# A change to a kernel

A Trainium2 kernel in raw Bass. Each change is traced through the code before it is run; then its result is given, and at the end why.

## The inputs

From the reference program:

~~~python
kernel_name = 'mk_gnn_preln_d2_gnn_r64_2385e5'
~~~

The reference program's inputs, by name, type and shape:

~~~text
x: float32 [50000, 96]
src: int32 [12500]
dst: int32 [12500]
edge_attr_96: float32 [12500, 96]
L0_gnn_W_self: float32 [96, 96]
L0_gnn_W_neigh: float32 [96, 96]
L0_gnn_b: float32 [96]
L1_gnn_W_edge: float32 [96, 96]
L1_gnn_b_edge: float32 [96]
L1_gnn_eps: float32 []
L1_gnn_W1: float32 [96, 96]
L1_gnn_b1: float32 [96]
L1_gnn_W2: float32 [96, 96]
L1_gnn_b2: float32 [96]
~~~

## The kernel

This version passes the check below. Parts that the changes do not touch are left out, as marked.

~~~python
from collections import Counter
from contextlib import ExitStack, contextmanager
import numpy as np
import concourse.bass as bass
from concourse import mybir
N_NODES = 50000
N_EDGES = 12500
H = 96
LN_EPS = 1e-5
P = 128
LAST_ACT = range(5)
RING = 4
ACT_TILES = ((), (), (0, 1), (2, 3), (4, 5), (6, 7))
OWN_TILES = (8, 9)
HALF = 5
UNIT = 2 * HALF
COLS = HALF * P
K1 = H + 1
PAIRS = -(-N_NODES // (UNIT * P))
ROWS = N_NODES // (P * UNIT) * UNIT
SLOTS = -(-N_EDGES // (UNIT * P)) * UNIT * P
ETILES = SLOTS // P
EUNITS = ETILES // UNIT
CHUNKS = 2 * EUNITS
FULL_ROWS = N_EDGES // P
REST = N_EDGES - FULL_ROWS * P
MAP_ROWS = 80
BIG = 1 << 17
f32, bf16, i32 = mybir.dt.float32, mybir.dt.bfloat16, mybir.dt.int32
ALU = mybir.AluOpType
ACT = mybir.ActivationFunctionType
class Tally:
    def __init__(self):
        self.base, self.now, self.per, self.i = Counter(), Counter(), {}, None
    def at(self, name, k=1):
        fixed = self.base[name] + self.now[name] + k
        if self.i is None or not self.per.get(name):
            return fixed
        return self.i * self.per[name] + fixed
    def take(self, name, n=1):
        value = self.at(name)
        self.now[name] += n
        return value
    @contextmanager
    def loop(self, engine, times, per):
        self.base.update(self.now)
        self.now.clear()
        with engine.Fori(0, times) as i:
            self.i, self.per = i, per
            yield i
            for name, n in self.now.items():
                assert n == per.get(name, 0), (name, n, per.get(name))
        self.i, self.per = None, {}
        self.now.clear()
        for name, n in per.items():
            self.base[name] += n * times
LN_TICKS = 12
RSQRT_MAGIC = float(0x5F1FFFF9 - (1 << 22) - (1 << 30))
RSQRT_K, RSQRT_C = 0.703952253, 0.703952253 * 2.38924456
N1_LAST = 2 * PAIRS
F2_LAST = 2 * PAIRS
SIDES = 2 * EUNITS
def build(nc, x, src, dst, edge_attr, w_self, w_neigh, b_self, w_edge, b_edge, eps, w1, b1, w2, b2, out):
    slot_of_node = nc.dram_tensor("slot_of_node", (N_NODES, 1), i32, kind="Internal").ap()
    x_slots = nc.dram_tensor("x_slots", (2 * EUNITS, P, UNIT * H), f32, kind="Internal").ap()
    table = [nc.dram_tensor(f"neigh_table{l}", (SLOTS, H), f32, kind="Internal").ap() for l in range(3)]
    edge_rows = nc.dram_tensor("edge_rows", (SLOTS, H), f32, kind="Internal").ap()
    cont_rows = nc.dram_tensor("cont_rows", (SLOTS,), bf16, kind="Internal").ap()
    with ExitStack() as ctx:
        def sb(name, shape, dt=f32):
            return ctx.enter_context(nc.sbuf_tensor(name, shape, dt))
        def sem(name):
            return ctx.enter_context(nc.semaphore(name))
        ident = sb("ident", [P, P])
        w_raw = sb("w_raw", [H, 5, H])
        WS = sb("WS", [K1, K1])
        WN = sb("WN", [K1, K1])
        WE = sb("WE", [K1, H])
        W1 = sb("W1", [K1, H])
        W1S = sb("W1S", [K1, H])
        W2 = sb("W2", [K1, H])
# ... lines 82 to 93 left out
        R = sb("R", [P, RING, UNIT, H])
        z1 = sb("z1", [P, UNIT, K1])
# ... lines 96 to 99 left out
        ga = sb("ga", [K1, COLS])
        gb = sb("gb", [K1, COLS])
# ... lines 102 to 104 left out
        G = sb("G", [P, 2, HALF, H])
        T = sb("T", [P, 2, HALF, H])
        S = sb("S", [K1, 2, COLS])
# ... lines 108 to 115 left out
        F = {f"F{k}": ctx.enter_context(nc.psum_tensor(f"F{k}", [P, 1024], f32)) for k in range(3)}
        Nb = {f"N{k}": ctx.enter_context(nc.psum_tensor(f"N{k}", [P, 512], f32)) for k in range(2)}
        full = {k: sem(f"{k}_full") for k in (*F, *Nb)}
        done = {k: sem(f"{k}_done") for k in (*F, *Nb)}
        z_full = {k: sem(f"{k}_full") for k in ("z1", "z2")}
# ... lines 121 to 123 left out
        x_in = [sem(f"x_in{b}") for b in range(RING)]
# ... lines 125 to 138 left out
        t_full = sem("t_full")
        t_out = [sem(f"t_out{u}") for u in range(2)]
# ... lines 141 to 160 left out
        def node_rows(t, pair):
            own = t[0:P * ROWS, :].rearrange("(p r) f -> p r f", p=P)
            return own[:, bass.ds(pair * UNIT, UNIT), :]
        def last_rows(t):
            return t[N_NODES - P * UNIT:N_NODES, :].rearrange("(p r) f -> p r f", p=P)
        def slot_rows(t, chunk):
            return t[bass.ds(chunk * COLS, COLS), :].rearrange("(t p) f -> p t f", p=P)
        block = ctx.enter_context(nc.Block())
        @block.sync
        def _(sp):
            t = Tally()
            for n, w in enumerate((w_self, w_neigh, w_edge, w1, w2)):
                sp.dma_start(w_raw[:, n, :], w).then_inc(loaded_w, 16)
            sp.dma_start(R[:, 0], node_rows(x, 0)).then_inc(x_in[0], 16)
            sp.wait_ge(consts_dve, 1)
            cut = FULL_ROWS * P
# ... lines 177 to 183 left out
            for q in range(1, RING):
                sp.dma_start(R[:, q], node_rows(x, q)).then_inc(x_in[q], 16)
            sp.wait_ge(consts_dve, 3)
            for m, b in ((WS, b_self), (WE, b_edge), (W1, b1), (W1S, b1), (W2, b2)):
# ... lines 188 to 198 left out
            sp.dma_start(same[:, 1:SLOTS], cont_rows[0:SLOTS - 1].rearrange("(a e) -> a e", a=1)
                         .broadcast_to([K1, SLOTS - 1])).then_inc(same_ready, 16)
            def nodes(i, k, load=True, sage=True, last=False, slots=False):
                if load:
                    sp.wait_ge(y_out[k], 16 * (i + 1))
                    rows = last_rows(x) if last else node_rows(x, 4 * i + 4 + k)
                    sp.dma_start(R[:, k], rows).then_inc(x_in[k], 16)
                t.take("N1", int(sage))
                sp.wait_ge(done["N1"], t.take("N1") + 1)
                b = (k + 1) % RING
                if last and not load:
                    for j in range(RING):
                        sp.wait_ge(y_out[j], 16 * (PAIRS // RING - (j == b)))
                rows = last_rows(out) if last and not load else node_rows(out, 4 * i + 1 + k)
                sp.dma_start(rows, R[:, b]).then_inc(y_out[b], 16)
                if slots:
                    u = k % 2
                    sp.wait_ge(xg_in[u], 16 * UNIT * (2 * i + k // 2 + 1))
                    sp.dma_start(x_slots[bass.ds(4 * i + k, 1), :, :].rearrange("a p c -> (a p) c"),
                                 xg[:, u].rearrange("p t f -> p (t f)")).then_inc(xg_out[u], 16)
            t.take("N1")
            nodes(-1, 3, load=False)
            TURNS = PAIRS // RING - 1
            with t.loop(sp, SIDES // RING, {"N1": 8}) as i:
                for k in range(RING):
                    nodes(i, k, slots=True)
            with t.loop(sp, TURNS - 1 - SIDES // RING, {"N1": 8}) as i:
                for k in range(RING):
                    nodes(i + SIDES // RING, k)
            for k in range(RING):
                nodes(TURNS - 1, k, last=k == RING - 1)
            nodes(TURNS, 0, load=False)
            nodes(TURNS, 1, load=False)
            nodes(TURNS, 2, load=False, sage=False, last=True)
            for l in range(3):
                with t.loop(sp, EUNITS, {"T": 2}) as i:
                    for u in range(2):
                        sp.wait_ge(t_full, t.take("T"))
                        sp.dma_start(slot_rows(table[l], 2 * i + u), T[:, u]).then_inc(t_out[u], 16)
            sp.wait_ge(t_out[0], 16 * 3 * EUNITS)
            sp.wait_ge(t_out[1], 16 * 3 * EUNITS)
            sp.wait_ge(xg_out[0], 16 * EUNITS)
            sp.wait_ge(xg_out[1], 16 * EUNITS)
            sp.wait_ge(edges_copied, 32)
            def last_loads(turn, u, n1=None):
                if n1 is not None:
                    sp.wait_ge(done["N1"], n1)
                for k, j in ((0, turn), (1, turn + EUNITS)):
                    sp.dma_start(xg[:, u, k * HALF:(k + 1) * HALF, :].rearrange("p t f -> p (t f)"),
                                 x_slots[bass.ds(j, 1), :, u * HALF * H:(u + 1) * HALF * H]
                                 .rearrange("a p c -> (a p) c")).then_inc(e_in[u], 16)
                sp.dma_start(T[:, u], slot_rows(table[2], 2 * turn + u)).then_inc(e_in[u], 16)
                if n1 is not None:
                    sp.wait_ge(full["F2"], F2_LAST + 1 + 2 * (2 * turn + u - 2))
                sp.dma_start(er[:, u], slot_rows(edge_rows, 2 * turn + u)).then_inc(e_in[u], 16)
            last_loads(0, 0)
            last_loads(0, 1)
# ... lines 256 to 263 left out
        def _(pool):
# ... lines 265 to 273 left out
            def order():
                pool.sem_inc(pool_order, 1)
            def copy_indices(to, of):
                pool.tensor_copy(to, of).then_inc(idx_copied, 1)
                pool.wait_ge(idx_copied, t.take("copy"))
                order()
            def map_unit(unit, u, first):
                if not first:
                    pool.wait_ge(map_in[u], 16 * UNIT * t.at("map", 0))
                    order()
                copy_indices(ering[:, u], end_idx[:, bass.ds(unit * UNIT, UNIT), :])
                for k in range(UNIT):
                    pool.indirect_dma_start(
                        out=slot_of_node, out_offset=bass.IndirectOffsetOnAxis(ap=ering[:, u, k, 0:1], axis=0),
                        in_=ering[:, u, k, 1:2], in_offset=None, bounds_check=N_NODES - 1,
                        oob_is_err=False).then_inc(map_in[u], 16)
            def map_lookup(unit, u):
                copy_indices(iring[:, u], x_idx[:, bass.ds(unit * UNIT, UNIT)])
                for k in range(UNIT):
                    pool.indirect_dma_start(
                        out=qring[:, u, k:k + 1], out_offset=None, in_=slot_of_node,
                        in_offset=bass.IndirectOffsetOnAxis(ap=iring[:, u, k:k + 1], axis=0),
                        bounds_check=N_NODES - 1, oob_is_err=False).then_inc(q_in[u], 16)
            def rows_unit(unit, u, first):
                if not first:
                    pool.wait_ge(xg_out[u], 16 * t.at("rows", 0))
# ... lines 300 to 337 left out
            def neighbours(l, c, u, use):
                pool.wait_ge(g_zero[u], use)
                order()
                copy_indices(iring[:, u, 0:HALF], q_idx[:, bass.ds(c * HALF, HALF)])
                for k in range(HALF):
                    pool.indirect_dma_start(
                        out=G[:, u, k, :], out_offset=None, in_=table[l],
                        in_offset=bass.IndirectOffsetOnAxis(ap=iring[:, u, k:k + 1], axis=0),
                        bounds_check=SLOTS - 1, oob_is_err=False).then_inc(g_in[u], 16)
# ... lines 347 to 372 left out
            def gather(c, use):
                neighbours(2, c, use[1], 2 * EUNITS + use[0] + 1)
# ... lines 375 to 388 left out
        def _(pe):
            t = Tally()
            def claim(name):
                pe.wait_ge(done[name], t.at(name))
            def fill(name, last):
                last.then_inc(full[name], 1)
                t.take(name)
            def transposes(name, z):
                for k in range(HALF):
                    last = nc.tensor.transpose(F[name][0:z.shape[2], k * P:(k + 1) * P], z[:, k, :], ident[:])
                fill(name, last)
            def wide(name, w, h, rows, more=()):
                for lo, n in ((0, 512), (512, COLS - 512)):
                    tiles = [k for k in range(HALF) if lo <= k * P < lo + n] if more else []
                    last = nc.tensor.matmul(F[name][0:rows, lo:lo + n], w, h[:, lo:lo + n] if not callable(h)
                                            else h(lo, n), start=True, stop=True)
                    for k in tiles:
                        last = nc.tensor.matmul(F[name][0:H, k * P:(k + 1) * P], more[k], ident[:],
                                                start=False, stop=True, skip_group_check=True)
                fill(name, last)
            def tall(name, h, w, width, rows=None):
                if rows is not None:
                    nc.tensor.matmul(Nb[name][:, 0:HALF * width], ident[:], rows.rearrange("p t f -> p (t f)"),
                                     start=True, stop=True)
                for k in range(HALF):
                    last = nc.tensor.matmul(Nb[name][:, k * width:(k + 1) * width], h[:, k * P:(k + 1) * P], w,
                                            start=rows is None, stop=True, skip_group_check=rows is not None)
                fill(name, last)
            pe.wait_ge(consts_pool, 3)
            pe.wait_ge(loaded_w, 16 * 5)
            claim("F0")
            for n in range(5):
                last = nc.tensor.transpose(F["F0"][0:H, n * H:(n + 1) * H], w_raw[:, n, :],
                                           ident[0:H, 0:H])
            fill("F0", last)
            pe.wait_ge(rows_ready, 1)
            claim("N0")
            for k in range(3):
                last = nc.tensor.transpose(Nb["N0"][:, k * ETILES:(k + 1) * ETILES], rows_f[:, k, :],
                                           ident[0:ETILES, 0:ETILES])
            fill("N0", last)
            pe.wait_ge(weights_sb, 1)
            pe.wait_ge(loaded_b, 16 * 6)
            pe.wait_ge(consts_dve, 3)
            def hidden_layer(second_half):
                if second_half:
                    claim("N1")
                    tall("N1", gb, W2[:], H)
                else:
                    claim("F2")
                    claim("N0")
                    tall("N0", ga, W2[:], H)
            def nodes(first, second, slots=False, before=True):
                if first:
                    pe.wait_ge(z_full["z1"], t.take("z1"))
                    claim("F0")
                    transposes("F0", z1[:, 0:HALF, :])
                if before:
                    hidden_layer(False)
                claim("F1")
                if first:
                    transposes("F1", z1[:, HALF:UNIT, :])
                if before:
                    hidden_layer(True)
                if first:
                    for _ in range(2):
                        claim("F0")
                        wide("F0", WS[:], ha, K1)
                        claim("F1")
                        wide("F1", WS[:], hb, K1)
                    claim("F0")
                    claim("N0")
                    tall("N0", ha, WS[:, 0:H], H)
                    claim("F1")
                    claim("N1")
                    tall("N1", hb, WS[:, 0:H], H)
                if second:
                    pe.wait_ge(z2_act, t.take("z2"))
                    pe.wait_ge(z_full["z2"], t.at("z2", 0))
                    claim("F2")
                    transposes("F2", z2[:, 0:HALF, :])
                    claim("F1")
                    transposes("F1", z2[:, HALF:UNIT, :])
                    claim("F2")
                    wide("F2", W1S[:], ga, H)
                    if slots:
                        pe.wait_ge(zg_full, t.take("zg"))
                        transposes("F0", zx[:, 0:HALF, :])
                    claim("F1")
                    wide("F1", W1S[:], gb, H)
                    if slots:
                        claim("F0")
                        transposes("F0", zx[:, HALF:UNIT, :])
            nodes(True, False, before=False)
            nodes(True, True, before=False)
            nodes(True, True)
            per = {"F0": 6, "F1": 10, "F2": 4, "N0": 4, "N1": 4, "z1": 2, "z2": 2}
            with t.loop(pe, SIDES // 2, {**per, "F0": 10, "zg": 2}):
                nodes(True, True, slots=True)
                nodes(True, True, slots=True)
            with t.loop(pe, (PAIRS - SIDES - 4) // 2, per):
                nodes(True, True)
                nodes(True, True)
            nodes(True, True)
            nodes(False, True)
            hidden_layer(False)
            claim("F1")
            hidden_layer(True)
            def columns(side, c):
                return lambda lo, n: state[:, bass.ds(side * SLOTS + c * COLS + lo, n)]
            def layer_step(l, turn, u, a, b, f):
                c = 2 * turn + u
                if a and l:
                    pe.wait_ge(g_in[u], 16 * HALF * (EUNITS * (l - 1) + turn + 1))
                    claim("F0")
                    wide("F0", WS[:], columns(0, c), K1, [G[:, u, k, :] for k in range(HALF)])
                if b:
                    pe.wait_ge(scanned, t.take("scan"))
                    claim("N0")
                    tall("N0", S[:, 1 - u], WN[:], K1)
                if f:
                    t_use = t.take("T")
                    if l < 2:
                        pe.wait_ge(t_full, t_use)
                        claim("F1")
                        wide("F1", WS[:], columns(1, c - 2), K1, [T[:, u, k, :] for k in range(HALF)])
            pe.wait_ge(done["F0"], t.at("F0", 0) + 1)
            for l in range(3):
                layer_step(l, 0, 0, True, False, False)
                layer_step(l, 0, 1, True, True, False)
                with t.loop(pe, EUNITS - 1, {"F0": 2 * (l > 0), "N0": 2, "F1": 2 * (l < 2), "scan": 2,
                                             "T": 2}) as i:
                    for u in range(2):
                        layer_step(l, i + 1, u, True, True, True)
                layer_step(l, EUNITS, 0, False, True, True)
                layer_step(l, EUNITS, 1, False, False, True)
            def last_step(turn, k, a, b, c):
                u, q, use = k % 2, 4 * turn + k, 2 * turn + k // 2
                if a:
                    pe.wait_ge(state_copied, t.take("hc"))
                    pe.wait_ge(g_in[u], 16 * HALF * (2 * EUNITS + use + 1))
                    claim("N0")
                    tall("N0", ha, WS[:, 0:H], H, G[:, u])
                    pe.wait_ge(e_in[u], 16 * 4 * (use + 1))
                    claim("N1")
                    tall("N1", hb, WS[:, 0:H], H, T[:, u])
                if c:
                    pe.wait_ge(h_mixed, t.take("mix"))
                    claim("F1")
                    wide("F1", W1[:], columns(1, q - 2), H)
                if b:
                    pe.wait_ge(z2_act, t.take("z2"))
                    pe.wait_ge(z_full["z2"], t.at("z2", 0))
                    claim("F0")
                    transposes("F0", z2[:, 0:HALF, :])
                    claim("F1")
                    transposes("F1", z2[:, HALF:UNIT, :])
                if c:
                    if not b:
                        claim("F1")
                    claim("N1")
                    tall("N1", gb, W2[:], H)
                if b:
                    claim("F2")
                    pe.wait_ge(done["F0"], t.at("F0"))
                    h = columns(0, q - 1)
                    for lo, n in ((0, 512), (512, COLS - 512)):
                        nc.tensor.matmul(F["F2"][0:H, lo:lo + n], WE[:], ga[:, lo:lo + n], start=True, stop=False)
                        last = nc.tensor.matmul(F["F2"][0:H, lo:lo + n], ident[0:K1, 0:H], h(lo, n),
                                                start=False, stop=True)
                    fill("F2", last)
                if a:
                    claim("F2")
                    transposes("F2", er[:, u])
# ... lines 563 to 571 left out
        def _(act):
# ... lines 573 to 575 left out
            def drain(name, to, rows, relu=True, order=False):
                act.wait_ge(full[name], t.take(name))
                if order:
                    act.sem_inc(act_order, 1)
                nc.scalar.activation(to, F[name][0:rows, 0:COLS], ACT.Relu if relu else ACT.Copy)\
                    .then_inc(done[name], 1)
            act.wait_ge(full["F0"], t.take("F0"))
            act.wait_ge(consts_dve, 3)
            for n, (m, w) in enumerate(((WS, 0), (WN, 1), (WE, 2), (W1, 3), (W2, 4))):
                last = nc.scalar.activation(m[0:H, 0:H], F["F0"][0:H, w * H:(w + 1) * H], ACT.Copy)
            last = nc.scalar.activation(W1S[0:H, :], F["F0"][0:H, 3 * H:4 * H], ACT.Copy)
            last.then_inc(done["F0"], 1)
            def normalise(rows, tiles):
                for k in tiles:
                    last = nc.scalar.activation(z2[:, k, 0:H], rows[:, k, :], ACT.Identity,
                                                bias=shift[:, k:k + 1], scale=rstd[:, k:k + 1])
                return last
            def nodes(b, first, second, slots=None):
                for n, tiles in enumerate(ACT_TILES):
                    if first:
                        name, to = (("F0", ha), ("F1", hb))[n % 2]
                        drain(name, to[:], K1)
                    if second and tiles:
                        if not any(ACT_TILES[:n]):
                            act.wait_ge(shift_ready, t.take("shift"))
                        last = normalise(R[:, b], tiles)
                        if not any(ACT_TILES[n + 1:]):
                            last.then_inc(z2_act, 1)
                if second:
                    drain("F2", ga[:], K1)
                    drain("F1", gb[:], K1)
                    drain("F2", ga[0:H, :], H)
                    if slots is not None:
                        drain("F0", state[:, bass.ds(slots * 2 * COLS, COLS)], K1, order=True)
                    drain("F1", gb[0:H, :], H)
                    if slots is not None:
                        drain("F0", state[:, bass.ds(slots * 2 * COLS + COLS, COLS)], K1, order=True)
            nodes(3, True, False)
            nodes(0, True, True)
            nodes(1, True, True)
            per = {"F0": 3 * RING, "F1": 5 * RING, "F2": 2 * RING, "shift": RING}
            with t.loop(act, SIDES // RING, {**per, "F0": 5 * RING}) as i:
                for k in range(RING):
                    nodes((2 + k) % RING, True, True, slots=4 * i + k)
            with t.loop(act, (PAIRS - SIDES - 4) // RING, per):
                for k in range(RING):
                    nodes((2 + k) % RING, True, True)
            nodes(2, True, True)
            nodes(3, False, True)
            def layer_step(l, c, a, f):
                if a and l:
                    drain("F0", state[:, bass.ds(c * COLS, COLS)], K1, order=True)
                if f and l < 2:
                    drain("F1", state[:, bass.ds(SLOTS + (c - 2) * COLS, COLS)], K1, order=True)
            for l in range(3):
                layer_step(l, 0, True, False)
                layer_step(l, 1, True, False)
                with t.loop(act, EUNITS - 1, {"F0": 2 * (l > 0), "F1": 2 * (l < 2)}) as i:
                    for u in range(2):
                        layer_step(l, 2 * i + 2 + u, True, True)
                layer_step(l, CHUNKS, False, True)
                layer_step(l, CHUNKS + 1, False, True)
            act.wait_ge(done["F0"], t.at("F0", 0) + 1)
            act.wait_ge(done["F1"], t.at("F1", 0) + 1)
            def copy_states(q):
                nc.scalar.activation(ha[:], state[:, bass.ds(q * COLS, COLS)], ACT.Copy)
                nc.scalar.activation(hb[:], state[:, bass.ds(SLOTS + q * COLS, COLS)], ACT.Copy)\
                    .then_inc(state_copied, 1)
            def last_step(turn, k, a, b, c, more=True):
                q = 4 * turn + k
                if c:
                    drain("F1", gb[0:H, :], H)
                if b:
                    drain("F0", state[:, bass.ds((q - 1) * COLS, COLS)], K1, order=True)
                    drain("F1", state[:, bass.ds(SLOTS + (q - 1) * COLS, COLS)], K1, order=True)
                if a:
                    act.wait_ge(full["N1"], t.take("N1", 1 + c))
                    act.sem_inc(act_order, 1)
                    if more:
                        copy_states(q + 1)
                if b:
                    drain("F2", state[0:H, bass.ds((q - 1) * COLS, COLS)], H, order=True)
                if a:
                    act.wait_ge(shift_ready, t.take("shift"))
                    normalise(R[:, k], LAST_ACT).then_inc(z2_act, 1)
                    drain("F2", ga[0:H, :], H, relu=False)
            copy_states(0)
# ... lines 663 to 673 left out
        def _(dve):
# ... lines 675 to 708 left out
            nc.vector.tensor_tensor(rows_f[:, 2, :], cont[:], rows_i[:, 1, :], ALU.add).then_inc(rows_ready, 1)
            dve.wait_ge(full["N0"], t.take("N0"))
            dve.wait_ge(consts_pool, 4)
            idx_t = Nb["N0"]
# ... lines 713 to 716 left out
            dve.sem_inc(done["N0"], 1)
            def tick(last):
                last.then_inc(ln_tick, 1)
                dve.wait_ge(ln_tick, t.take("ln"))
            def statistics(rows, col):
                for k in range(UNIT):
                    last = nc.vector.bn_stats(st[:, col + k, :], rows[:, k, :])
                return last
            def moments(c):
                nc.vector.tensor_tensor(mean[:, c], st[:, c, 1], st[:, c, 4], ALU.add)
                nc.vector.tensor_tensor(diff[:, c], st[:, c, 1], st[:, c, 4], ALU.subtract)
                tick(nc.vector.scalar_tensor_tensor(out=var[:, c], in0=st[:, c, 2], scalar=H * LN_EPS,
                                                    in1=st[:, c, 5], op0=ALU.add, op1=ALU.add))
                nc.vector.tensor_scalar(mean[:, c], mean[:, c], 0.5, None, ALU.mult)
                tick(nc.vector.scalar_tensor_tensor(out=diff[:, c], in0=diff[:, c], scalar=-0.125, in1=diff[:, c],
                                                    op0=ALU.mult, op1=ALU.mult))
                tick(nc.vector.scalar_tensor_tensor(out=var[:, c], in0=var[:, c], scalar=-0.5 / H,
                                                    in1=diff[:, c], op0=ALU.mult, op1=ALU.add))
                tick(nc.vector.tensor_scalar(rstd[:, c].bitcast(i32), var[:, c].bitcast(i32), -0.5, RSQRT_MAGIC,
                                             ALU.mult, ALU.add))
                tick(nc.vector.scalar_tensor_tensor(out=diff[:, c], in0=var[:, c], scalar=3.0 * RSQRT_K,
                                                    in1=rstd[:, c], op0=ALU.mult, op1=ALU.mult))
                tick(nc.vector.tensor_tensor(diff[:, c], diff[:, c], rstd[:, c], ALU.mult))
                tick(nc.vector.scalar_tensor_tensor(out=rstd[:, c], in0=diff[:, c], scalar=1.5 * RSQRT_C,
                                                    in1=rstd[:, c], op0=ALU.add, op1=ALU.mult))
                tick(nc.vector.scalar_tensor_tensor(out=diff[:, c], in0=var[:, c], scalar=1.0 / 2.25,
                                                    in1=rstd[:, c], op0=ALU.mult, op1=ALU.mult))
                tick(nc.vector.tensor_tensor(diff[:, c], diff[:, c], rstd[:, c], ALU.mult))
                tick(nc.vector.scalar_tensor_tensor(out=diff[:, c], in0=diff[:, c], scalar=5.0 / 3.0,
                                                    in1=diff[:, c], op0=ALU.add, op1=ALU.mult))
                tick(nc.vector.scalar_tensor_tensor(out=rstd[:, c], in0=diff[:, c], scalar=1.25,
                                                    in1=rstd[:, c], op0=ALU.add, op1=ALU.mult))
            def normalise(rows, z, col, tiles=range(UNIT)):
                for k in tiles:
                    last = nc.vector.tensor_scalar(z[:, k, 0:H], rows[:, k, :], mean[:, col + k:col + k + 1],
                                                   rstd[:, col + k:col + k + 1], ALU.subtract, ALU.mult)
                return last
            def layernorm(rows, z):
                tick(statistics(rows, UNIT))
                moments(slice(UNIT, 2 * UNIT))
                return normalise(rows, z, UNIT)
            def add_rows(name, to, rows):
                dve.wait_ge(full[name], t.take(name))
                nc.vector.tensor_tensor(to, rows, Nb[name][:, 0:HALF * H].rearrange("p (t f) -> p t f", f=H),
                                        ALU.add).then_inc(done[name], 1)
            lo, hi = slice(0, HALF), slice(HALF, UNIT)
            def nodes(i, k, first=True, second=True, ahead=True, slots=False, slots_before=True):
                t.take("F1", 3 * first + 2 * second)
                t.take("F0", 3 * first + 2 * (slots and slots_before))
                mine, before = R[:, (k + 2) % RING], R[:, (k + 1) % RING]
                if first:
                    add_rows("N0", mine[:, lo], mine[:, lo])
                    add_rows("N1", mine[:, hi], mine[:, hi])
                    dve.wait_ge(done["N1"], t.at("N1", 0) + 1)
                    last = statistics(mine, 0)
                    if ahead:
                        dve.wait_ge(x_in[k], 16 * (i + 2))
                        last = statistics(R[:, k], UNIT)
                    if slots:
                        dve.wait_ge(xg_in[k % 2], 16 * UNIT * (2 * i + k // 2 + 1))
                        last = statistics(xg[:, k % 2], 2 * UNIT)
                    tick(last)
                    if second:
                        dve.wait_ge(z2_act, t.take("z2_act"))
                    moments(slice(0, (1 + ahead + slots) * UNIT))
                    nc.vector.scalar_tensor_tensor(out=shift[:], in0=mean[:, 0:UNIT], scalar=-1.0,
                                                   in1=rstd[:, 0:UNIT], op0=ALU.mult, op1=ALU.mult)\
                        .then_inc(shift_ready, 1)
                if second:
                    add_rows("N0", before[:, lo], before[:, lo])
                    add_rows("N1", before[:, hi], before[:, hi])
                if first:
                    if second:
                        dve.wait_ge(full["F1"], t.at("F1", -1))
                    normalise(mine, z2, 0, OWN_TILES).then_inc(z_full["z2"], 1)
                if ahead:
                    dve.wait_ge(full["F1"], t.at("F1"))
                    normalise(R[:, k], z1, UNIT).then_inc(z_full["z1"], 1)
                if slots:
                    if slots_before:
                        dve.wait_ge(full["F0"], t.at("F0", 0))
                    normalise(xg[:, k % 2], zx, 2 * UNIT).then_inc(zg_full, 1)
            t.take("F0")
            for q in range(2):
                dve.wait_ge(x_in[q], 16)
                if q:
                    dve.wait_ge(full["F1"], t.at("F1"))
                layernorm(R[:, q], z1).then_inc(z_full["z1"], 1)
            nodes(-1, 2, second=False)
            nodes(-1, 3)
            turns, with_slots = PAIRS // RING - 1, SIDES // RING
            for k in range(RING):
                nodes(0, k, slots=True, slots_before=k > 0)
            per = {"F1": 5 * RING, "F0": 3 * RING, "N0": 2 * RING, "N1": 2 * RING, "ln": RING * LN_TICKS,
                   "z2_act": RING}
            with t.loop(dve, with_slots - 1, {**per, "F0": 5 * RING}) as i:
                for k in range(RING):
                    nodes(i + 1, k, slots=True)
            t.take("F0", 2)
            with t.loop(dve, turns - with_slots, per) as i:
                for k in range(RING):
                    nodes(i + with_slots, k)
            nodes(turns, 0, ahead=False)
            nodes(turns, 1, ahead=False)
            nodes(turns, 2, first=False, ahead=False)
            t.take("F2", 2 * PAIRS)
            def scan(c, u, data):
                if not (isinstance(c, int) and c == 0):
                    dve.wait_ge(scanned, t.at("scan", 0))
                nc.vector.tensor_tensor_scan(S[:, u], same[:, bass.ds(c * COLS, COLS)], data,
                                             S[:, 1 - u, COLS - 1:COLS], ALU.mult, ALU.add)\
                    .then_inc(scanned, 1)
                t.take("scan")
            dve.wait_ge(same_ready, 16)
            dve.wait_ge(done["F0"], t.at("F0", 0) + 1)
            def layer_step(l, turn, u, a, b, f, reused=True):
                c = 2 * turn + u
                if a:
                    if l:
                        dve.wait_ge(full["F0"], t.at("F0"))
                        nc.vector.memset(G[:, u], 0.0).then_inc(g_zero[u], 1)
                        dve.wait_ge(done["F0"], t.take("F0") + 1)
                    scan(c, u, state[:, bass.ds(c * COLS, COLS)])
                if b:
                    dve.wait_ge(full["N0"], t.take("N0"))
                    sums = Nb["N0"][:, 0:HALF * K1].rearrange("p (t f) -> p t f", f=K1)
                    degrees = rdeg[:, bass.ds((c - 1) * HALF, HALF)]
                    if l == 0:
                        nc.vector.reciprocal(degrees, sums[:, :, H]).then_inc(deg_done, 1)
                        dve.wait_ge(deg_done, t.take("deg"))
                    if reused:
                        dve.wait_ge(t_out[1 - u], 16 * (l * EUNITS + turn - 1 + u))
                        dve.wait_ge(full["F1"], t.at("F1", 0))
                    nc.vector.tensor_tensor(T[:, 1 - u], sums[:, :, 0:H],
                                            degrees.unsqueeze(2).broadcast_to([P, HALF, H]),
                                            ALU.mult).then_inc(t_full, 1)
                    dve.wait_ge(t_full, t.take("T"))
                    dve.sem_inc(done["N0"], 1)
                if f:
                    t.take("F1", int(l < 2))
            for l in range(3):
                layer_step(l, 0, 0, True, False, False)
                layer_step(l, 0, 1, True, True, False, reused=l > 0)
                start = 1
                if l == 0:
                    layer_step(l, 1, 0, True, True, True, reused=False)
                    layer_step(l, 1, 1, True, True, True)
                    start = 2
                with t.loop(dve, EUNITS - start, {"scan": 2, "N0": 2, "T": 2, "deg": 2 * (l == 0),
                                                  "F1": 2 * (l < 2), "F0": 2 * (l > 0)}) as i:
                    for u in range(2):
                        layer_step(l, i + start, u, True, True, True)
                layer_step(l, EUNITS, 0, False, True, True)
                layer_step(l, EUNITS, 1, False, False, True)
            for b in range(RING):
                dve.wait_ge(y_out[b], 16 * (PAIRS // RING))
            def last_step(turn, k, a, b, c, reused=True):
                u, q, use = k % 2, 4 * turn + k, 2 * turn + k // 2
                if a:
                    dve.wait_ge(e_in[u], 16 * 4 * (use + 1))
                    if reused:
                        dve.wait_ge(yo[u], 16 * HALF * (use - 1))
                    add_rows("N0", R[:, k, lo], xg[:, u, lo])
                    add_rows("N1", R[:, k, hi], xg[:, u, hi])
                    nc.vector.memset(G[:, u], 0.0).then_inc(g_zero[u], 1)
                    dve.wait_ge(done["N1"], t.at("N1", 0) + 1)
                    tick(statistics(R[:, k], 0))
                    dve.wait_ge(z2_act, t.take("z2_act"))
                    moments(slice(0, UNIT))
                    nc.vector.scalar_tensor_tensor(out=shift[:], in0=mean[:, 0:UNIT], scalar=-1.0,
                                                   in1=rstd[:, 0:UNIT], op0=ALU.mult, op1=ALU.mult)\
                        .then_inc(shift_ready, 1)
                if c:
                    t.take("F1")
                    r = R[:, (k - 2) % RING, hi]
                    add_rows("N1", r, r)
                if b:
                    dve.wait_ge(done["F2"], t.take("F2") + 1)
                    dve.wait_ge(scanned, t.at("scan", 0))
                    nc.vector.tensor_tensor_scan(S[0:H, 1 - u], same[0:H, bass.ds((q - 1) * COLS, COLS)],
                                                 state[0:H, bass.ds((q - 1) * COLS, COLS)],
                                                 S[0:H, u, COLS - 1:COLS],
                                                 ALU.mult, ALU.add).then_inc(scanned, 1)
                    dve.wait_ge(scanned, t.take("scan"))
                    dve.wait_ge(done["F1"], t.take("F1") + 1)
                    h = state[0:H, bass.ds(SLOTS + (q - 1) * COLS, COLS)]
                    nc.vector.scalar_tensor_tensor(out=h, in0=h, scalar=eps1[0:H, :], in1=S[0:H, 1 - u],
                                                   op0=ALU.mult, op1=ALU.add).then_inc(h_mixed, 1)
                if a:
                    t.take("F2")
                    own = [k for k in range(UNIT) if k not in LAST_ACT]
                    normalise(R[:, k], z2, 0, own).then_inc(z_full["z2"], 1)
            for k in range(RING):
                last_step(0, k, True, k > 0, k > 1, reused=False)
# ... lines 911 to 916 left out
_INS = ["x", "src", "dst", "edge_attr_96", "L0_gnn_W_self", "L0_gnn_W_neigh", "L0_gnn_b", "L1_gnn_W_edge",
        "L1_gnn_b_edge", "L1_gnn_eps", "L1_gnn_W1", "L1_gnn_b1", "L1_gnn_W2", "L1_gnn_b2"]
def kernel(**inputs):
# ... lines 920 to 923 left out
    for name in _INS:
# ... lines 925 to 928 left out
        args.append(nc.dram_tensor("in_" + name, a.shape, mybir.dt.from_np(a.dtype), kind="ExternalInput").ap())
    out = nc.dram_tensor("out", (N_NODES, H), f32, kind="ExternalOutput").ap()
# ... lines 931 to 934 left out
~~~

## The check

Each version is built for the chip and then run in the instruction-level simulator with its race detector on. The run must end, and the outputs must be finite and agree with the reference within bounds. A version can fail by a data race, a semaphore race, a deadlock, NaN or inf, wrong values, a read of memory that it has not written, or a refusal by the build. The simulator fills memory that was never written with NaN and refuses most reads of bytes that still belong to an earlier tile.

## Change 1, to the kernel above

~~~diff
--- before.py
+++ after.py
@@ -59,6 +59,7 @@
 RSQRT_K, RSQRT_C = 0.703952253, 0.703952253 * 2.38924456
 N1_LAST = 2 * PAIRS
 F2_LAST = 2 * PAIRS
+LATE = 8
 SIDES = 2 * EUNITS
 def build(nc, x, src, dst, edge_attr, w_self, w_neigh, b_self, w_edge, b_edge, eps, w1, b1, w2, b2, out):
     slot_of_node = nc.dram_tensor("slot_of_node", (N_NODES, 1), i32, kind="Internal").ap()
@@ -218,23 +219,39 @@
                                  xg[:, u].rearrange("p t f -> p (t f)")).then_inc(xg_out[u], 16)
             t.take("N1")
             nodes(-1, 3, load=False)
-            TURNS = PAIRS // RING - 1
             with t.loop(sp, SIDES // RING, {"N1": 8}) as i:
                 for k in range(RING):
                     nodes(i, k, slots=True)
-            with t.loop(sp, TURNS - 1 - SIDES // RING, {"N1": 8}) as i:
+            def step(q, **more):
+                nodes((q - 2) // RING, (q - 2) % RING, **more)
+            for q in range(SIDES + 2, PAIRS - 2 * LATE):
+                step(q)
+            def store(l, chunk, u):
+                sp.wait_ge(t_full, t.take("T"))
+                sp.dma_start(slot_rows(table[l], chunk), T[:, u]).then_inc(t_out[u], 16)
+            def turn_stores(l, turn):
+                store(l, 2 * turn - 1, 1)
+                store(l, 2 * turn, 0)
+            store(0, 0, 0)
+            with t.loop(sp, EUNITS - 1, {"T": 2}) as i:
+                turn_stores(0, i + 1)
+            store(0, CHUNKS - 1, 1)
+            store(1, 0, 0)
+            q = PAIRS - 2 * LATE
+            with t.loop(sp, LATE // RING, {"T": 2 * RING, "N1": 2 * RING}) as i:
                 for k in range(RING):
-                    nodes(i + SIDES // RING, k)
-            for k in range(RING):
-                nodes(TURNS - 1, k, last=k == RING - 1)
-            nodes(TURNS, 0, load=False)
-            nodes(TURNS, 1, load=False)
-            nodes(TURNS, 2, load=False, sage=False, last=True)
-            for l in range(3):
-                with t.loop(sp, EUNITS, {"T": 2}) as i:
-                    for u in range(2):
-                        sp.wait_ge(t_full, t.take("T"))
-                        sp.dma_start(slot_rows(table[l], 2 * i + u), T[:, u]).then_inc(t_out[u], 16)
+                    turn_stores(1, 4 * i + 1 + k)
+                    nodes(i + (q - 2 + k) // RING, (q - 2 + k) % RING)
+            turn_stores(1, EUNITS - 1)
+            store(1, CHUNKS - 1, 1)
+            store(2, 0, 0)
+            for turn in range(1, 1 + LATE):
+                turn_stores(2, turn)
+                q = PAIRS - 1 - LATE + turn
+                step(q, load=q < PAIRS - 2, last=q == PAIRS - 3)
+            turn_stores(2, EUNITS - 1)
+            store(2, CHUNKS - 1, 1)
+            step(PAIRS, load=False, sage=False, last=True)
             sp.wait_ge(t_out[0], 16 * 3 * EUNITS)
             sp.wait_ge(t_out[1], 16 * 3 * EUNITS)
             sp.wait_ge(xg_out[0], 16 * EUNITS)
@@ -486,14 +503,8 @@
             with t.loop(pe, SIDES // 2, {**per, "F0": 10, "zg": 2}):
                 nodes(True, True, slots=True)
                 nodes(True, True, slots=True)
-            with t.loop(pe, (PAIRS - SIDES - 4) // 2, per):
+            for q in range(SIDES + 3, PAIRS - 2 * LATE):
                 nodes(True, True)
-                nodes(True, True)
-            nodes(True, True)
-            nodes(False, True)
-            hidden_layer(False)
-            claim("F1")
-            hidden_layer(True)
             def columns(side, c):
                 return lambda lo, n: state[:, bass.ds(side * SLOTS + c * COLS + lo, n)]
             def layer_step(l, turn, u, a, b, f):
@@ -516,12 +527,23 @@
             for l in range(3):
                 layer_step(l, 0, 0, True, False, False)
                 layer_step(l, 0, 1, True, True, False)
-                with t.loop(pe, EUNITS - 1, {"F0": 2 * (l > 0), "N0": 2, "F1": 2 * (l < 2), "scan": 2,
-                                             "T": 2}) as i:
+                late = LATE if l else 0
+                layer = {"F0": 2 * (l > 0), "N0": 2, "F1": 2 * (l < 2), "scan": 2, "T": 2}
+                if l:
+                    both = {name: layer.get(name, 0) + per.get(name, 0) // 2 for name in {**per, **layer}}
+                    with t.loop(pe, late, both) as i:
+                        for u in range(2):
+                            layer_step(l, i + 1, u, True, True, True)
+                        nodes(True, True)
+                with t.loop(pe, EUNITS - 1 - late, layer) as i:
                     for u in range(2):
-                        layer_step(l, i + 1, u, True, True, True)
+                        layer_step(l, i + 1 + late, u, True, True, True)
                 layer_step(l, EUNITS, 0, False, True, True)
                 layer_step(l, EUNITS, 1, False, False, True)
+            nodes(False, True)
+            hidden_layer(False)
+            claim("F1")
+            hidden_layer(True)
             def last_step(turn, k, a, b, c):
                 u, q, use = k % 2, 4 * turn + k, 2 * turn + k // 2
                 if a:
@@ -617,11 +639,8 @@
             with t.loop(act, SIDES // RING, {**per, "F0": 5 * RING}) as i:
                 for k in range(RING):
                     nodes((2 + k) % RING, True, True, slots=4 * i + k)
-            with t.loop(act, (PAIRS - SIDES - 4) // RING, per):
-                for k in range(RING):
-                    nodes((2 + k) % RING, True, True)
-            nodes(2, True, True)
-            nodes(3, False, True)
+            for q in range(SIDES + 3, PAIRS - 2 * LATE):
+                nodes((q - 1) % RING, True, True)
             def layer_step(l, c, a, f):
                 if a and l:
                     drain("F0", state[:, bass.ds(c * COLS, COLS)], K1, order=True)
@@ -630,11 +649,21 @@
             for l in range(3):
                 layer_step(l, 0, True, False)
                 layer_step(l, 1, True, False)
-                with t.loop(act, EUNITS - 1, {"F0": 2 * (l > 0), "F1": 2 * (l < 2)}) as i:
+                late = LATE if l else 0
+                layer = {"F0": 2 * (l > 0), "F1": 2 * (l < 2)}
+                if l:
+                    both = {name: RING * layer.get(name, 0) + per[name] for name in per}
+                    with t.loop(act, late // RING, both) as i:
+                        for k in range(RING):
+                            for u in range(2):
+                                layer_step(l, 8 * i + (2 + 2 * k + u), True, True)
+                            nodes((PAIRS - 2 * LATE - 1 + k) % RING, True, True)
+                with t.loop(act, EUNITS - 1 - late, layer) as i:
                     for u in range(2):
-                        layer_step(l, 2 * i + 2 + u, True, True)
+                        layer_step(l, 2 * i + (2 * late + 2 + u), True, True)
                 layer_step(l, CHUNKS, False, True)
                 layer_step(l, CHUNKS + 1, False, True)
+            nodes((PAIRS - 1) % RING, False, True)
             act.wait_ge(done["F0"], t.at("F0", 0) + 1)
             act.wait_ge(done["F1"], t.at("F1", 0) + 1)
             def copy_states(q):
@@ -760,7 +789,11 @@
                 nc.vector.tensor_tensor(to, rows, Nb[name][:, 0:HALF * H].rearrange("p (t f) -> p t f", f=H),
                                         ALU.add).then_inc(done[name], 1)
             lo, hi = slice(0, HALF), slice(HALF, UNIT)
-            def nodes(i, k, first=True, second=True, ahead=True, slots=False, slots_before=True):
+            def nodes(i, k, first=True, second=True, ahead=True, slots=False, slots_before=True,
+                      after=True):
+                if after:
+                    dve.wait_ge(full["F1"], t.at("F1"))
+                    normalise(R[:, (k + 3) % RING], z1, UNIT).then_inc(z_full["z1"], 1)
                 t.take("F1", 3 * first + 2 * second)
                 t.take("F0", 3 * first + 2 * (slots and slots_before))
                 mine, before = R[:, (k + 2) % RING], R[:, (k + 1) % RING]
@@ -789,22 +822,19 @@
                     if second:
                         dve.wait_ge(full["F1"], t.at("F1", -1))
                     normalise(mine, z2, 0, OWN_TILES).then_inc(z_full["z2"], 1)
-                if ahead:
-                    dve.wait_ge(full["F1"], t.at("F1"))
-                    normalise(R[:, k], z1, UNIT).then_inc(z_full["z1"], 1)
                 if slots:
                     if slots_before:
                         dve.wait_ge(full["F0"], t.at("F0", 0))
                     normalise(xg[:, k % 2], zx, 2 * UNIT).then_inc(zg_full, 1)
             t.take("F0")
-            for q in range(2):
-                dve.wait_ge(x_in[q], 16)
-                if q:
-                    dve.wait_ge(full["F1"], t.at("F1"))
-                layernorm(R[:, q], z1).then_inc(z_full["z1"], 1)
+            dve.wait_ge(x_in[0], 16)
+            layernorm(R[:, 0], z1).then_inc(z_full["z1"], 1)
+            dve.wait_ge(x_in[1], 16)
+            tick(statistics(R[:, 1], UNIT))
+            moments(slice(UNIT, 2 * UNIT))
             nodes(-1, 2, second=False)
             nodes(-1, 3)
-            turns, with_slots = PAIRS // RING - 1, SIDES // RING
+            with_slots = SIDES // RING
             for k in range(RING):
                 nodes(0, k, slots=True, slots_before=k > 0)
             per = {"F1": 5 * RING, "F0": 3 * RING, "N0": 2 * RING, "N1": 2 * RING, "ln": RING * LN_TICKS,
@@ -813,13 +843,10 @@
                 for k in range(RING):
                     nodes(i + 1, k, slots=True)
             t.take("F0", 2)
-            with t.loop(dve, turns - with_slots, per) as i:
-                for k in range(RING):
-                    nodes(i + with_slots, k)
-            nodes(turns, 0, ahead=False)
-            nodes(turns, 1, ahead=False)
-            nodes(turns, 2, first=False, ahead=False)
-            t.take("F2", 2 * PAIRS)
+            def step(q, **more):
+                nodes((q - 2) // RING, (q - 2) % RING, **more)
+            for q in range(SIDES + 2, PAIRS - 2 * LATE):
+                step(q)
             def scan(c, u, data):
                 if not (isinstance(c, int) and c == 0):
                     dve.wait_ge(scanned, t.at("scan", 0))
@@ -862,12 +889,29 @@
                     layer_step(l, 1, 0, True, True, True, reused=False)
                     layer_step(l, 1, 1, True, True, True)
                     start = 2
-                with t.loop(dve, EUNITS - start, {"scan": 2, "N0": 2, "T": 2, "deg": 2 * (l == 0),
-                                                  "F1": 2 * (l < 2), "F0": 2 * (l > 0)}) as i:
+                layer = {"scan": 2, "N0": 2, "T": 2, "deg": 2 * (l == 0), "F1": 2 * (l < 2), "F0": 2 * (l > 0)}
+                q = PAIRS - 2 * LATE
+                if l == 1:
+                    with t.loop(dve, LATE // RING, {name: RING * layer.get(name, 0) + per.get(name, 0)
+                                                    for name in {**per, **layer}}) as i:
+                        for k in range(RING):
+                            for u in range(2):
+                                layer_step(l, 4 * i + (1 + k), u, True, True, True)
+                            nodes(i + (q - 2 + k) // RING, (q - 2 + k) % RING)
+                    start += LATE
+                if l == 2:
+                    for turn in range(1, 1 + LATE):
+                        for u in range(2):
+                            layer_step(l, turn, u, True, True, True)
+                        q = PAIRS - 1 - LATE + turn
+                        step(q, ahead=q < PAIRS - 2, after=q < PAIRS - 1)
+                    start += LATE
+                with t.loop(dve, EUNITS - start, layer) as i:
                     for u in range(2):
                         layer_step(l, i + start, u, True, True, True)
                 layer_step(l, EUNITS, 0, False, True, True)
                 layer_step(l, EUNITS, 1, False, False, True)
+            step(PAIRS, first=False, ahead=False, after=False)
             for b in range(RING):
                 dve.wait_ge(y_out[b], 16 * (PAIRS // RING))
             def last_step(turn, k, a, b, c, reused=True):
~~~

### Trace

1. The diff in order, with N_NODES = 50000, H = 96, PAIRS = 40, EUNITS = 10, CHUNKS = 20, SIDES = 20, RING = 4, LATE = 8.
- Constant `LATE = 8`.
- SP: node turns are unrolled or moved between table stores. Touches R, `x_in`, `y_out`, `T`, `t_full`, `t_out`.
- PE nodes: the loop of `(PAIRS - SIDES - 4) // 2` becomes `range(23, 24)`. The rest of the node units move into layers 1 and 2, and the closing hidden layers go after layer 2. Touches F0, F1, F2, N0, N1, `z_full`, `z2_act`.
- ACT: the same move. Touches ha, hb, ga, gb, `state`, `shift_ready`.
- DVE `nodes`: the z1 normalise moves from the end (unit q+2) to the start (unit q+1), under `after`.
- DVE prologue: only z1 of unit 0 is written, and unit 1 gets its moments only.
- DVE: `step(q)` for `range(22, 24)`, eight units in layer 1, eight in layer 2, and `step(PAIRS, ...)` after layer 2.
- The line `t.take("F2", 2 * PAIRS)` goes.

2. Unit numbers on DVE. `nodes(i, k)` serves q = 4i+k+2, with `mine` = R[q%4] and `before` = R[(q-1)%4]. `nodes(-1, 2)` is q=0, `nodes(-1, 3)` is q=1, `nodes(0, k)` is 2..5, and the slot loop of 4 trips is 6..21. Then step(22) and step(23) follow. Layer 1: i=0,k=0 gives 22//4 = 5, 22%4 = 2, so q=24, and the last is 31. Layer 2: q = 31+turn, so 32..39. Then 40 with `first=False`. All 40 units are covered once.

3. Does the moved z1 write race with the transposes? At q=0 the wait is `full["F1"]` ≥ `t.at("F1")` = 1, before the take. Fill 1 is PE unit 0's second-half transpose, so z1 may receive unit 1. q=0 takes 3 and q=1 waits for 4, which is unit 1's transpose. q=1 takes 5, so q=2 waits for 9, which is unit 2's transpose. The numbers suit. The mean and rstd columns from UNIT on still hold unit q+1 at that point, because `moments` of step q comes later on the same engine. For q=38, `after` holds and R[3] is unit 39; for q=39 `after` is off. This closes.

4. SP numbering. The slot loop handles 2..21, the Python loop 22 and 23, the layer 1 loop 24..31 and the layer 2 turns 32..39. `load` stops at q=38 and `last` is at q=37, as before with `nodes(TURNS - 1, 3)`. Step(40) stores the last rows. The table stores give 20 per layer: 1 + 2·9 + 1. Each layer counts out.

5. PE numbering. `nodes(True, False, before=False)` is p=0, `nodes(True, True, before=False)` is p=1, the next is p=2, and the slot loop of 10 trips by 2 is p=3..22. `for q in range(SIDES + 3, PAIRS - 2 * LATE)` is the one value 23. Then comes layer 0 with no node unit. Layer 1 has p=24..31 and layer 2 has p=32..39. ACT ends its early part at the same unit: its `range(23, 24)` is also one unit.

6. What does DVE step q need from PE? The PE call p does `hidden_layer` first, then the sage talls, then z2 of p-1 into ga and gb. z2 of unit 0 goes through at p=1, so its W2 product comes in `hidden_layer` at p=2. In general call p gives hidden p-2. DVE step q runs `add_rows("N0", mine[:, lo], ...)` for sage q, then under `second` `add_rows("N0", before[:, lo], ...)` for hidden q-1. That comes from PE call q+1. So DVE step q cannot finish until PE has entered call q+1.

7. The edge before layer 0, by count of `full["N0"]`. PE fills: 1 in the prologue for the index transposes, 24 sage talls for p=0..23, and 22 hidden talls for p=2..23. Total 47. DVE takes: 1 in the prologue, 24 sage adds for q=0..23, and 23 hidden adds for q=1..23. Total 48. The last N0 take in step(23), hidden 22, therefore waits for 48, while PE has signalled 47 on leaving its early units.

8. Can PE supply fill 48 elsewhere? After p=23 it runs `pe.wait_ge(done["F0"], ...)`, then layer 0. `layer_step(0, 0, 0, True, False, False)` does nothing for l=0. `layer_step(0, 0, 1, True, True, False)` executes `pe.wait_ge(scanned, t.take("scan"))`, value 1, before `tall("N0", S[:, 1 - u], WN[:], K1)`. That tall would be fill 48, although with the wrong contents. Who increments `scanned`? The printed increments are both on DVE: in `scan`, called from DVE's layer steps, and in the last part. DVE's first scan stands after `for q in range(SIDES + 2, PAIRS - 2 * LATE): step(q)`, thus after step(23). So PE waits for a scan, and DVE waits for an N0 fill. Neither instruction stream can go round its own wait, since each engine has its own in-order instruction stream and they meet only through semaphores (the Trainium skill, Trainium Architecture — The Big Picture).

9. Does the earlier z1 write change this? It hands z1 of unit 24 to PE at the start of DVE step(23), so call 24 could start its first transposes. But PE call 24 is placed after layer 0 and turn 1 of layer 1, and program order on PE keeps it there. The z1 move does not break the cycle.

10. Did the earlier code have this edge? PE ran all of p=0..39, `nodes(False, True)` and the last `hidden_layer` before layer 0, so DVE steps 23, 39 and 40 each found their fill. The fault is new.

11. The same offset inside layers 1 and 2, briefly. DVE step(24) in layer 1 would need PE call 25, which is behind PE's turn 2, whose scans are behind DVE step(24). Step(39) would need `nodes(False, True)`, now after the whole of layer 2. The schedule closes a circle at each of these places too.

12. Could other engines stop earlier or produce an error first? SP step(23) waits on `done["N1"]` for hidden 22, which never comes either; it just stops with them. ACT for p=23 needs shift of unit 22, available from DVE step(22), whose hidden 21 comes from p=23. So everything up to DVE step(23) advances. R, z1 and z2 keep their waits there, and no stray read was found. The Tally assertions hold: the layer 1 DVE loop has 8 N0 takes for layers plus 8 for nodes, and the PE dictionary `both` gives 2+2 N0 per trip.

13. Weighing. The circle PE(`scanned` ≥ 1) → DVE step(23) (`full["N0"]` ≥ 48) → PE call 24 is fixed by program order and holds on every schedule. It is met before any layer work. The forecast is a deadlock, with the run stopping just ahead of layer 0.

Verdict before the run: it deadlocks (chance of passing: 3 in 100).

### Result

The version deadlocked.

~~~text
DeadlockException: Deadlock detected!
simulate(): machine quiescent with 9 timeline(s) still parked — deadlock:
  Core 0: DVE waits for PE, PE waits for DVE.
  The program has branches, so an instruction said to be still to come may never run.
  Core 0: DVE is stuck at I-6830 (TensorTensor, kernel.py:789): N0_full (Sem103) is 47 and must be >= 48. PE I-2408 (Matmult, kernel.py:431) would add 1, but comes 5 instructions after I-2403, where PE is stuck; 29 more instructions would add to it.
  Core 0: PE is stuck at I-2403 (EventSemaphore, just before kernel.py:431): scanned (Sem140) is 0 and must be >= 1. DVE I-6838 (TensorScalarPtr, kernel.py:853) would add 1, but comes 5 instructions after I-6830, where DVE is stuck; 45 more instructions would add to it.
  Core 0: SP is stuck at I-221 (DMACopy, kernel.py:214): N1_done (Sem109) is 47 and must be >= 48. DVE I-6832 (TensorTensor, kernel.py:789) would add 1, but comes 1 instruction after I-6830, where DVE is stuck; 41 more instructions would add to it.
  Core 0: ACT is stuck at I-4236 (EventSemaphore, just before kernel.py:602): F1_full (Sem101) is 118 and must be >= 119. PE I-2459 (Matmult, kernel.py:423) would add 1, but comes 26 instructions after I-2403, where PE is stuck; 37 more instructions would add to it.
  Core 0: PL is stuck at I-1140 (EventSemaphore): t_out0 (Sem143) is 0 an
~~~

## Trying a fix

Steps 7 and 8 found it: `N0_full` 47 of 48 holds DVE, `scanned` 0 of 1 holds PE; step 11 gives its repeats. A whole earlier PE unit would strand its sage fill in N0, so only `hidden_layer` moves. Separately, DVE's dropped F2 take weakens `last_step`'s wait.

~~~diff
--- before.py
+++ after.py
@@ -506,4 +506,9 @@
             for q in range(SIDES + 3, PAIRS - 2 * LATE):
                 nodes(True, True)
+            def hidden_after():
+                hidden_layer(False)
+                claim("F1")
+                hidden_layer(True)
+            hidden_after()
             def columns(side, c):
                 return lambda lo, n: state[:, bass.ds(side * SLOTS + c * COLS + lo, n)]
@@ -535,5 +540,6 @@
                         for u in range(2):
                             layer_step(l, i + 1, u, True, True, True)
-                        nodes(True, True)
+                        nodes(True, True, before=False)
+                        hidden_after()
                 with t.loop(pe, EUNITS - 1 - late, layer) as i:
                     for u in range(2):
@@ -541,8 +547,6 @@
                 layer_step(l, EUNITS, 0, False, True, True)
                 layer_step(l, EUNITS, 1, False, False, True)
-            nodes(False, True)
-            hidden_layer(False)
-            claim("F1")
-            hidden_layer(True)
+            nodes(False, True, before=False)
+            hidden_after()
             def last_step(turn, k, a, b, c):
                 u, q, use = k % 2, 4 * turn + k, 2 * turn + k // 2
@@ -913,4 +917,5 @@
                 layer_step(l, EUNITS, 1, False, False, True)
             step(PAIRS, first=False, ahead=False, after=False)
+            t.take("F2", 2 * PAIRS)
             for b in range(RING):
                 dve.wait_ge(y_out[b], 16 * (PAIRS // RING))
~~~

PE then gives hidden 22 before layer 0, fill 48, and each late unit q gives sage q and hidden q-1, the order in which DVE step(q) takes them. Fills per unit stay 3 in F0, 5 in F1 and 2 each in F2, N0 and N1, so the loop tallies hold. The restored take makes the last F2 waits exact. The remaining risk is an ordering against Pool or last-part lines that are left out. Chance of passing: 84 in 100.

The patched version passed the check.

The patched version ends and passes, so the cycle before layer 0 is gone and the later node units get through as well; it was not run on a chip. The patch cures the fault and keeps the node units inside layers 1 and 2. It gives up, for the late units, the interleaving of hidden products with the next unit's z1 transposes. The restored F2 take was not tested alone.

## Why change 1 failed

The deciding rule comes from the code and the message: each engine's stream is in order, and each wait's next increment lies behind the other engine's wait. Before the change every PE node call stood ahead of layer 0, so a hidden product that came one call late did no harm. A chip would hang too (not run): the Trainium skill's "Debugging Trainium Hangs" names an unsatisfiable set of semaphore waits as a cause of hangs.

The trace in hindsight. The forecast was right, by the true cause. Steps 6 to 8 decided it, and SP's stop agrees with step 12. The circles that step 11 places inside layers 1 and 2 were never reached by the failing version; the patched version, which mends those places too, runs through them.

One omission: step 1 notes that `t.take("F2", 2 * PAIRS)` goes, yet no later step follows it. No printed DVE line before `last_step` then counts F2, so `dve.wait_ge(done["F2"], t.take("F2") + 1)` would ask for values 80 too low and could let the scan read `state` too early. The deadlock hid this.

To carry over. When a software-pipelined loop is cut and another phase is placed in the gap, compare fills and takes of each semaphore at the cut on both engines. A product delivered one call late leaves a wait across it. A removed counter advance needs the same recount.
